# A change to a kernel

A Trainium2 kernel in raw Bass. Each change is traced through the code before it is run; then its result is given, and at the end why.

## The inputs

The reference program's inputs, by name, type and shape:

~~~text
x: float32 [1, 256, 256]
ctx_768: float32 [1, 4096, 192]
mask_1x1xSxS2_bk0: bool [1, 1, 256, 4096]
L0_xattn_ln_gamma: float32 [256]
L0_xattn_ln_beta: float32 [256]
L0_xattn_Wq: float32 [256, 1024]
L0_xattn_Wkv: float32 [192, 2048]
L0_xattn_Wo: float32 [1024, 256]
L0_xattn_bo: float32 [256]
L0_attn_Wqkv_w: float32 [768, 256]
L0_attn_Wqkv_b: float32 [768]
L0_attn_proj: float32 [24, 16]
L0_attn_out_w: float32 [256, 256]
L0_attn_out_b: float32 [256]
L0_ffn_w_q: float32 [2048, 256]
L0_ffn_keys: float32 [8, 64, 2, 128]
L0_ffn_expert_down: float32 [4096, 256]
L0_ffn_expert_up: float32 [4096, 256]
L0_ffn_norm_w: float32 [256]
L1_xattn_Wq: float32 [256, 256]
L1_xattn_bq: float32 [256]
L1_xattn_Wk: float32 [192, 256]
L1_xattn_bk: float32 [256]
L1_xattn_Wv: float32 [192, 256]
L1_xattn_bv: float32 [256]
L1_attn_wq: float32 [256, 256]
L1_attn_bq: float32 [256]
L1_attn_wk: float32 [256, 256]
L1_attn_bk: float32 [256]
L1_attn_wv: float32 [256, 256]
L1_attn_bv: float32 [256]
L1_attn_wo: float32 [256, 256]
L1_attn_bo: float32 [256]
L1_ffn_W_gate_router: float32 [256, 8]
L1_ffn_expert_bias: float32 [8]
L1_ffn_Wg: float32 [8, 256, 192]
L1_ffn_Wu: float32 [8, 256, 192]
L1_ffn_Wd: float32 [8, 192, 256]
L1_ffn_Wg_s: float32 [256, 192]
L1_ffn_Wu_s: float32 [256, 192]
L1_ffn_Wd_s: float32 [192, 256]
~~~

## The kernel

This version passes the check below. Parts that the changes do not touch are left out, as marked.

~~~python
from contextlib import ExitStack
import numpy as np
import concourse.bass as bass
from concourse import mybir
STAGES = 6
ACT = mybir.ActivationFunctionType
ALU = mybir.AluOpType
AX = mybir.AxisListType
F32 = mybir.dt.float32
F32R = mybir.dt.float32r
BF16 = mybir.dt.bfloat16
U32 = mybir.dt.uint32
I32 = mybir.dt.int32
U8 = mybir.dt.uint8
P = 128
T = 256
TT = T // P
D = 256
DC = D // P
# ... lines 20 to 22 left out
NBLK = S2 // BLK
# ... lines 24 to 26 left out
LH, LM = 16, 24
EXPERTS = 4096
ET = EXPERTS // P
EH, NK = 8, 64
GS = 16
FF, MOE = 192, 8
FALL = (MOE + 1) * FF
FT = (FALL + P - 1) // P
UNITS = 2 * S2 // 1024
COLUMNS = ["L0_xattn_ln_gamma", "L0_xattn_ln_beta", "L0_ffn_norm_w", "L1_xattn_bq", "L1_attn_bq", "L1_attn_bk"]
EPS_OF_NORM = [1e-5] * 4 + [1e-6] + [1e-5] * 3
ROWS = ["L0_xattn_bo", "L0_attn_v_b", "L0_attn_out_b", "L1_attn_bv", "L1_attn_bo"]
class Chain:
    def __init__(self, eng, sem):
        self.eng, self.sem, self.n = eng, sem, 0
    def __call__(self, ins):
        self.n += 1
        ins.then_inc(self.sem, 1)
        self.eng.wait_ge(self.sem, self.n)
def build(nc, a, out):
    with ExitStack() as ctx:
        def sb(name, shape, dt=F32):
            return ctx.enter_context(nc.sbuf_tensor(name, shape, dt))
        def at_end(name, shape, back):
            return nc.alloc_sbuf_tensor_at(name, shape, F32R, offset=nc.sbuf_base - 4 * back)
        def sem(name):
            return ctx.enter_context(nc.semaphore(name))
        bank = [ctx.enter_context(nc.psum_tensor(f"bank{i}", [P, 512], F32)) for i in range(8)]
        ident = sb("ident", [P, P])
        turns = sb("turns", [P, XH])
        ones = sb("ones", [P, P])
# ... lines 58 to 70 left out
            return columns[:, k:k + 1]
        def row(name):
            k = ROWS.index(name) * D
            return rows[0:1, k:k + D]
        region_a = sb("region_a", [P, 14336])
        keys_in_a = at_end("keys_in_a", [P, 8 * BLK], 14336)
        wkv_parts = at_end("wkv_parts", [P, 2048], 14336 - 8192 - 2048)
        region_g = sb("region_g", [P, 8192])
        def keys_of(h):
            if h < 8:
                return keys_in_a[:, h * BLK:(h + 1) * BLK]
            return keys_in_u[:, (h - 8) * BLK:(h - 7) * BLK] if h < XH - 1 else keys_in_qT[:, :]
        v_blk = region_a[:, 4096:8192].rearrange("p (t n) -> p t n", t=KT_PER)
        wkv = region_a[:, 8192:12288].rearrange("p (c n) -> p c n", c=2)
        wq = region_a[:, 12288:14336].rearrange("p (c n) -> p c n", c=2)
        o_acc = region_g[:, 0:2048].rearrange("p (t n) -> p t n", t=TT)
        prob = region_g[:, 2048:4096].rearrange("p (b t k) -> p b t k", b=2, t=TT)
        probT = region_g[:, 4096:6144].rearrange("p (b t k) -> p b t k", b=2, t=TT)
        mask_w = region_g[:, 6144:8192]
        oT = region_g[:, 2048:4096].rearrange("p (c n) -> p c n", c=8)
        wo = sb("wo", [P, 8, D])
        qT = sb("qT", [P, 8, T])
        keys_in_qT = at_end("keys_in_qT", [P, BLK], 8 * T)
        qT_flat = qT[:, :, :].rearrange("p m q -> p (m q)")
        region_u = sb("region_u", [P, 8192])
        keys_in_u = at_end("keys_in_u", [P, 7 * BLK], 8192 - 4224)
        region_d = sb("region_d", [P, 8192])
# ... lines 98 to 107 left out
        def part(region, at, size):
            return region[:, at:at + size]
# ... lines 110 to 113 left out
        fq = part(region_a, 4096, 1024).rearrange("p (t h m) -> p t h m", t=TT, h=LH)
        fk = part(region_a, 5120, 1024).rearrange("p (t h m) -> p t h m", t=TT, h=LH)
        fqT = part(region_a, 6144, 1024).rearrange("p (c n) -> p c n", c=4)
        fkT = part(region_a, 7168, 1024).rearrange("p (c n) -> p c n", c=4)
        mixed0 = part(region_a, 8192, 4096).rearrange("p (h i) -> p h i", h=LH)
        mixed1 = part(region_a, 12288, 2048).rearrange("p (h i) -> p h i", h=LH)
        s2 = part(region_g, 0, 1024).rearrange("p (b t k) -> p b t k", b=2, t=TT)
        p2 = part(region_g, 1024, 1024).rearrange("p (b t k) -> p b t k", b=2, t=TT)
        p2T = part(region_g, 2048, 1024).rearrange("p (b k) -> p b k", b=2)
        v2 = part(region_g, 3072, TT * LH * 32).rearrange("p (t h d) -> p t h d", t=TT, h=LH)
        lin = part(region_g, 4672, TT * D).rearrange("p (t h d) -> p t h d", t=TT, h=LH)
# ... lines 125 to 138 stand in the diff
        hidden = region_g[:, :].rearrange("p (h t) -> p h t", h=ET)
        hot_lo = part(region_a, 0, GS * P).bitcast(BF16).rearrange("p (b l s) -> p b l s", b=2, s=GS)
        hot_hi = part(region_a, 2048, 3 * GS * ET).bitcast(BF16).rearrange("p (b w h s) -> p b w h s", b=2, w=3, s=GS)
# ... lines 142 to 186 left out
        k5T = part(region_g, 512, 512).rearrange("p (c n) -> p c n", c=DC)
        v5 = part(region_g, 1024, 512).rearrange("p (t n) -> p t n", t=TT)
        s5 = part(region_g, 1536, 512).rearrange("p (t n) -> p t n", t=TT)
        p5 = part(region_g, 2048, 512).rearrange("p (t n) -> p t n", t=TT)
        p5T = part(region_g, 2560, 512)
        keep5 = part(region_g, 6016, 512).rearrange("p (t n) -> p t n", t=TT)
        fill5 = part(region_g, 6528, 512).rearrange("p (t n) -> p t n", t=TT)
        wg6 = part(region_u, 0, DC * FALL).rearrange("p (c n) -> p c n", c=DC)
        wu6 = part(region_u, DC * FALL, DC * FALL).rearrange("p (c n) -> p c n", c=DC)
        wd6 = part(region_a, 0, FT * D).rearrange("p (m n) -> p m n", m=FT)
        owner6 = part(region_a, FT * D, FALL)[0:MOE + 1]
        wr6 = part(region_a, FT * D + FALL, DC * MOE).rearrange("p (c n) -> p c n", c=DC)
        ebias6 = part(region_a, FT * D + FALL + 16, MOE)
        iota6 = part(region_a, FT * D + FALL + 24, MOE)
        silu6 = part(region_g, 0, 2 * T).rearrange("p (b n) -> p b n", b=2)
        h6 = part(region_g, 512, FT * T).rearrange("p (m n) -> p m n", m=FT)
        w6T = part(region_g, 512 + FT * T, T)[0:MOE + 1]
        r6 = sb("r6", [P, 6, TT, MOE + 1])
        r6_i = sb("r6_i", [P, TT, 8], U32)
        r6_s = sb("r6_s", [P, TT])
        qk_bias = sb("qk_bias", [P, 8])
        q_ls = sb("q_ls", [P, TT, LH])
        k_ls = sb("k_ls", [P, TT, LH])
        k_max = sb("k_max", [P, LH])
        k_stab = sb("k_stab", [P, LH])
        nm2 = sb("nm2", [P, TT, LH])
        sum2 = sb("sum2", [P, TT, LH])
# ... lines 214 to 232 left out
        x_in, weights_in, mask_in, small_in, wkv_in, wo_in = (
            sem(n) for n in ("x_in", "weights_in", "mask_in", "small_in", "wkv_in", "wo_in"))
        ctx_landed, ctx_free = sem("ctx_landed"), sem("ctx_free")
        dve_step, act_step = sem("dve_step"), sem("act_step")
        consts_set = sem("consts_set")
        blocks_seen, blocks_counted, range_set = sem("blocks_seen"), sem("blocks_counted"), sem("range_set")
        xn_ready, xnT_psum, xnT_ready = sem("xn_ready"), sem("xnT_psum"), sem("xnT_ready")
        q_psum, q_ready = sem("q_psum"), sem("q_ready")
        wkv_upper_set, wkv_split, ctx_split, q_split, q_twice, k_upper_set, k_split, ctx_upper_set = (
            sem(n) for n in ("wkv_upper_set", "wkv_split", "ctx_split", "q_split", "q_twice", "k_upper_set", "k_split",
                             "ctx_upper_set"))
        bias_ready, k_psum, v_psum, v_ready = (
            sem(n) for n in ("bias_ready", "k_psum", "v_psum", "v_ready"))
        s_ready, nm_blk_ready, nm_ready, diff_ready, prob_ready, alpha_ready = (
            sem(n) for n in ("s_ready", "nm_blk_ready", "nm_ready", "diff_ready", "prob_ready", "alpha_ready"))
        pT_psum, pT_ready0, pT_ready1, o_psum, o_added = (
            sem(n) for n in ("pT_psum", "pT_ready0", "pT_ready1", "o_psum", "o_added"))
        l_scaled, run_kept = sem("l_scaled"), sem("run_kept")
        o_normed, oT_psum, oT_ready, y_psum, x_ready = (
            sem(n) for n in ("o_normed", "oT_psum", "oT_ready", "y_psum", "x_ready"))
        var_ready, rstd_ready = sem("var_ready"), sem("rstd_ready")
        stored = sem("stored")
        late_w_in, ctxT_in, ctx_rows_in, masks5_in, moe_in, moe_small_in = (
            sem(n) for n in ("late_w_in", "ctxT_in", "ctx_rows_in", "masks5_in", "moe_in", "moe_small_in"))
        q4_psum, q4_ready, qk4_psum, qk4_ready = (
            sem(n) for n in ("q4_psum", "q4_ready", "qk4_psum", "qk4_ready"))
        s4_psum, nm4_ready, diff4_ready, p4_ready, alpha4_ready, p4T_psum, p4T_ready0, p4T_ready1, o4_psum, o4_added = (
            sem(n) for n in ("s4_psum", "nm4_ready", "diff4_ready", "p4_ready", "alpha4_ready", "p4T_psum",
                             "p4T_ready0", "p4T_ready1", "o4_psum", "o4_added"))
        v5_ready = sem("v5_ready")
        o4_normed, o4T_psum, o4T_ready, ones4_set = (
            sem(n) for n in ("o4_normed", "o4T_psum", "o4T_ready", "ones4_set"))
        qkv5_psum, qkv5_ready, s5_psum, s5_ready, p5_ready, p5T_psum, p5T_ready, o5_psum = (
            sem(n) for n in ("qkv5_psum", "qkv5_ready", "s5_psum", "s5_ready", "p5_ready", "p5T_psum", "p5T_ready",
                             "o5_psum"))
        router_psum, router_exp, w6_ready, w6T_psum, w6T_ready, gate_psum, up6_psum, silu_ready, h6_ready = (
            sem(n) for n in ("router_psum", "router_exp", "w6_ready", "w6T_psum", "w6T_ready", "gate_psum", "up6_psum",
                             "silu_ready", "h6_ready"))
        up_in = sem("up_in")
        sim_in, experts_in, wsim_psum, wsim_ready, iota_in = (
            sem(n) for n in ("sim_in", "experts_in", "wsim_psum", "wsim_ready", "iota_in"))
        sim_psum, down_psum, gelu_ready, chosen_ready, chosenT_psum = (
            sem(n) for n in ("sim_psum", "down_psum", "gelu_ready", "chosen_ready", "chosenT_psum"))
        hit_ready, hot_ready, mixw_psum, hidden_ready = (
            sem(n) for n in ("hit_ready", "hot_ready", "mixw_psum", "hidden_ready"))
        lin_in, norm_done = sem("lin_in"), sem("norm_done")
        qk2_psum, q2_ready, k2_ready, v2_psum, v2_ready = (
            sem(n) for n in ("qk2_psum", "q2_ready", "k2_ready", "v2_psum", "v2_ready"))
        fq_psum, fk_psum, k_maxed, k_stab_ready, fq_arg, fk_arg, fq_ready, fk_ready = (
            sem(n) for n in ("fq_psum", "fk_psum", "k_maxed", "k_stab_ready", "fq_arg", "fk_arg", "fq_ready", "fk_ready"))
        k2_diag_zero, k2_diag_in, fq_diag_zero, fq_diag_in, pvT_ready, hvT_ready, turned_psum = (
            sem(n) for n in ("k2_diag_zero", "k2_diag_in", "fq_diag_zero", "fq_diag_in", "pvT_ready", "hvT_ready",
                             "turned_psum"))
        s2_psum, s2_ready, p2_ready, p2T_psum, p2T_ready, pv2_psum = (
            sem(n) for n in ("s2_psum", "s2_ready", "p2_ready", "p2T_psum", "p2T_ready", "pv2_psum"))
        fT_psum, fqT_ready, fkT_ready, mix_psum, mix_ready, hv_psum = (
            sem(n) for n in ("fT_psum", "fqT_ready", "fkT_ready", "mix_psum", "mix_ready", "hv_psum"))
        gap_ready, gap_exp, att_ready, attT_psum, attT_ready = (
            sem(n) for n in ("gap_ready", "gap_exp", "att_ready", "attT_psum", "attT_ready"))
# ... lines 292 to 302 left out
        def layer_norm(dve, step, src, dst, after=None, meanwhile=None):
# ... lines 304 to 309 left out
            nc.vector.tensor_scalar(var[:, :], mv[:, :, 1], EPS_OF_NORM[norms[0]], None, ALU.add).then_inc(var_ready, 1)
# ... lines 311 to 347 left out
        def _(sp):
# ... lines 349 to 351 left out
            sp.dma_start(ident[:, :], a["ident"]).then_inc(small_in, 16)
# ... lines 353 to 361 left out
            first = sp.value_load(rng_i[0:1, 0:1], min_val=0, max_val=NBLK - 1)
# ... lines 363 to 368 left out
            with sp.Fori(0, n_blocks) as i:
                sp.wait_ge(ctx_free, i + 1)
                load_block(within(sp, first + i))
            sp.dma_start(wo[:, :, :], a["Wo"].rearrange("(c p) n -> p c n", p=P)).then_inc(wo_in, 16)
            for dst, name in ((wqk2, "wqk2"), (wv2, "wv2"), (wo2, "wo2")):
                sp.dma_start(dst, a[name].rearrange("(c p) n -> p c n", p=P)).then_inc(lin_in, 16)
            for dst, name in ((proj, "proj"), (minus_half, "minus_half"), (mixT, "mixT"), (qk_bias[:, :], "qk_bias")):
# ... lines 376 to 406 stand in the diff
                sp.dma_start(wq4, a["wq4"].rearrange("(c p) n -> p c n", p=P)).then_inc(late_w_in, 16)
                sp.dma_start(wk4T, a["wk4T"].rearrange("(c p) n -> p c n", p=P)).then_inc(late_w_in, 16)
# ... lines 409 to 414 left out
            if STAGES >= 5:
                for w, name in enumerate(("wq5", "wk5", "wv5", "wo5")):
                    sp.dma_start(w5[:, w], a[name].rearrange("(c p) n -> p c n", p=P)).then_inc(late_w_in, 16)
                sp.wait_ge(x_ready, 3)
                sp.dma_start(keep5, a["keep5"].rearrange("p (t n) -> p t n", t=TT)).then_inc(masks5_in, 16)
                sp.dma_start(fill5, a["fill5"].rearrange("p (t n) -> p t n", t=TT)).then_inc(masks5_in, 16)
            if STAGES >= 6:
                sp.dma_start(wr6, a["wr6"].rearrange("(c p) n -> p c n", p=P)).then_inc(moe_small_in, 16)
                sp.dma_start(ebias6, a["ebias6"].partition_broadcast(P)).then_inc(moe_small_in, 16)
                sp.dma_start(iota6, a["iota"][:, 0:MOE]).then_inc(moe_small_in, 16)
                sp.dma_start(owner6, a["owner6"]).then_inc(moe_small_in, 16)
# ... lines 426 to 429 left out
                sp.dma_start(wd6[0:FALL - full * P, full], a["wd6"][full * P:FALL]).then_inc(moe_in, 16)
            sp.wait_ge(x_ready, STAGES)
# ... lines 432 to 434 left out
        def _(pe):
# ... lines 436 to 529 left out
            for t in range(TT):
                dst = bank[4][:, t * D:(t + 1) * D]
                nc.tensor.matmul(dst, lhsT=ones[0:1, :], rhs=row("L0_xattn_bo"), start=True, stop=False)
                for c in range(8):
                    mm = nc.tensor.matmul(dst, lhsT=oT[:, c, t * P:(t + 1) * P], rhs=wo[:, c, :],
                                          start=False, stop=c == 7)
# ... lines 536 to 544 stand in the diff
                                          lhsT=wqk2[:, c, m * P:(m + 1) * P], rhs=xnT[:, c, :],
                                          start=c == 0, stop=c == DC - 1)
                if m % 2:
                    mm.then_inc(qk2_psum, 1)
            for t in range(TT):
                dst = bank[6][:, t * D:(t + 1) * D]
                nc.tensor.matmul(dst, lhsT=ones[0:1, :], rhs=row("L0_attn_v_b"), start=True, stop=False)
# ... lines 552 to 555 left out
            for x2, sq, ready, psum, first in ((q2T, q2sq, q2_ready, fq_psum, 0), (k2T, k2sq, k2_ready, fk_psum, 2)):
                pe.wait_ge(ready, 5)
# ... lines 558 to 566 left out
            def scores2(h):
                if h >= 2:
                    pe.wait_ge(s2_ready, h - 1)
# ... lines 570 to 572 left out
                mm.then_inc(s2_psum, 1)
            def turn2(h):
# ... lines 575 to 577 left out
                for j in range(TT):
                    for t in range(TT):
                        mm = nc.tensor.transpose(bank[6 + h % 2][:, (2 * j + t) * P:(2 * j + t + 1) * P],
                                                 p2[:, h % 2, t, j * P:(j + 1) * P], ident[:, :])
                mm.then_inc(p2T_psum, 1)
            def head_rows(banks, h):
                return banks[h // 8][32 * (h % 4):32 * (h % 4) + 32, (h // 4 % 2) * T:(h // 4 % 2 + 1) * T]
            def values2(h):
                pe.wait_ge(p2T_ready, h + 1)
                for j in range(TT):
# ... lines 588 to 593 stand in the diff
                if h < LH:
                    scores2(h)
                if 1 <= h <= LH:
# ... lines 597 to 615 stand in the diff
                    pe.wait_ge(mix_ready, 3 * (c - 1))
                for k in range(2):
                    nc.tensor.matmul(bank[own[k]][:, :], lhsT=fkT[:, c, 0:P],
                                     rhs=fq_diag[:, c, 2 * k:2 * k + 2, :].rearrange("p g n -> p (g n)"),
                                     start=True, stop=True).then_inc(mix_psum, 1)
                nc.tensor.matmul(bank[own[2]][:, :], lhsT=fkT[:, c, P:T], rhs=fq_diag[:, c, :, P:T],
                                 start=True, stop=True).then_inc(mix_psum, 1)
# ... lines 623 to 629 left out
            def turn_back(src, first):
                for t in range(TT):
                    for c in range(4):
                        mm = nc.tensor.transpose(bank[first + t][:, c * P:(c + 1) * P], src[:, c, t * P:(t + 1) * P],
                                                 ident[:, :])
# ... lines 635 to 640 stand in the diff
            products(3)
            mixed_values(2)
            turn_back(pvT, 6)
            mixed_values(3)
            pe.wait_ge(hvT_ready, 2)
            turn_back(hvT, 0)
# ... lines 647 to 663 stand in the diff
                        mm = nc.tensor.matmul(bank[2 + 2 * t + half][:, :], lhsT=xnT[:, c, t * P:(t + 1) * P],
                                              rhs=w_sim[:, c, half * 512:(half + 1) * 512],
                                              start=c == 0, stop=c == DC - 1)
                    mm.then_inc(sim_psum, 1)
            pe.wait_ge(experts_in, 32)
# ... lines 669 to 817 left out
            pe.wait_ge(moe_small_in, 64)
# ... lines 819 to 826 left out
            def gate_and_up(m):
# ... lines 828 to 836 left out
                        mm.then_inc(psum, 1)
                if m == 0:
                    pe.wait_ge(w6_ready, 1)
                    for t in range(TT):
                        mm = nc.tensor.transpose(bank[2][0:MOE + 1, t * P:(t + 1) * P], r6[:, 5, t, :], ident[:, :])
                    mm.then_inc(w6T_psum, 1)
                    pe.wait_ge(w6T_ready, 1)
                mm = nc.tensor.matmul(bank[5 + m % 2][0:n, T:2 * T], lhsT=owner6[:, m * P:m * P + n], rhs=w6T,
                                      start=True, stop=True)
                mm.then_inc(up6_psum, 1)
            def down(m):
                n = rows_of(m)
                pe.wait_ge(h6_ready, m + 1)
                for t in range(TT):
                    mm = nc.tensor.matmul(bank[(7, 0)[t]][:, 0:D], lhsT=h6[0:n, m, t * P:(t + 1) * P],
                                          rhs=wd6[0:n, m, :], start=m == 0, stop=m == FT - 1)
                if m == FT - 1:
# ... lines 854 to 860 left out
        def _(act):
# ... lines 862 to 867 left out
            for j in range(4):
                two = slice(2 * j, 2 * j + 2)
                act.wait_ge(q_psum, j + 1)
                nc.scalar.activation(qT[:, two, :], bank[2 + j][:, :].rearrange("p (m q) -> p m q", m=2),
                                     ACT.Copy, scale=XD ** -0.5).then_inc(q_ready, 1)
# ... lines 873 to 875 left out
                for s in range(2):
                    own, other = slice(64 * s, 64 * s + 64), slice(64 * (1 - s), 64 * (1 - s) + 64)
                    nc.scalar.copy(q_upper[other, two, s, :], qT[own, two, :]).then_inc(q_twice, 1)
            act.wait_ge(range_set, 1)
            n_blocks = act.value_load(rng_i[0:1, 1:2], min_val=1, max_val=NBLK)
            with act.Fori(0, n_blocks) as i:
                base = act.snap(i * XH)
                base8 = act.snap(i * 8)
                for j in range(8):
# ... lines 885 to 888 left out
                    nc.scalar.copy(keys_of(2 * j + 1)[64:128], bank[2 * (j % 2)][64:128, :]).then_inc(k_upper_set, 1)
# ... lines 890 to 902 left out
                def copy_pT(h):
# ... lines 904 to 906 left out
                    nc.scalar.copy(probT[:, h % 2, 1, :], bank[5][:, :]).then_inc(pT_ready1, 1)
# ... lines 908 to 912 left out
            for j in range(0, 4, 2):
                act.wait_ge(oT_psum, j + 1)
                nc.scalar.copy(oT[:, 2 * j:2 * j + 2, :],
                               bank[j][:, :].rearrange("p (m q) -> p m q", m=2)).then_inc(oT_ready, 1)
# ... lines 917 to 922 stand in the diff
                act.wait_ge(qk2_psum, 3 + m // 2)
                ins = nc.scalar.activation(k2T[:, m, :], bank[4 + m // 2][:, (m % 2) * T:(m % 2 + 1) * T], ACT.Identity,
# ... lines 925 to 934 stand in the diff
                    act.wait_ge(p2T_psum, h - 1)
                for t in range(TT):
                    nc.scalar.activation(p2[:, h % 2, t, :], s2[:, h % 2, t, :], ACT.Exp, scale=-1.0,
                                         bias=nm2[:, t, h:h + 1], accum_out=sum2[:, t, h:h + 1]).then_inc(p2_ready, 1)
            def copy_p2T(h):
# ... lines 940 to 942 left out
                nc.scalar.copy(p2T[:, h % 2, :], bank[6 + h % 2][:, :]).then_inc(p2T_ready, 1)
            def two_chunks(b):
                return bank[b][:, :].rearrange("p (c n) -> p c n", c=2)
            for h in range(LH + 1):
                if h < LH:
# ... lines 948 to 962 stand in the diff
                act.wait_ge(hv_psum, 2 * k + 2)
                nc.scalar.copy(hvT[:, 2 * k:2 * k + 2, :], two_chunks((3, 5)[k])).then_inc(hvT_ready, 1)
            act.wait_ge(attT_psum, 1)
            nc.scalar.copy(attT[:, 0, :], bank[0][:, 0:T]).then_inc(attT_ready, 1)
            if STAGES < 3:
# ... lines 968 to 977 stand in the diff
            for b in range(ET // 2):
                act.wait_ge(down_psum, b + 1)
# ... lines 980 to 982 left out
            if STAGES < 4:
# ... lines 984 to 986 left out
            nc.scalar.copy(xnT[:, 0, :], bank[0][:, 0:T]).then_inc(xnT_ready, 1)
            act.wait_ge(qk4_psum, 1)
            nc.scalar.copy(qk_a, bank[3][:, 0:T]).then_inc(qk4_ready, 1)
# ... lines 990 to 1000 left out
            def copy_p4T(u):
# ... lines 1002 to 1004 left out
                nc.scalar.copy(p4T[:, u % 2, 0:512], bank[4][:, :]).then_inc(p4T_ready0, 1)
# ... lines 1006 to 1011 left out
            nc.scalar.copy(o4T_a, bank[0][:, 0:T]).then_inc(o4T_ready, 1)
# ... lines 1013 to 1016 left out
            nc.scalar.copy(xnT[:, 0, :], bank[0][:, 0:T]).then_inc(xnT_ready, 1)
            act.wait_ge(qkv5_psum, 2)
            for m in range(DC):
                nc.scalar.activation(k5T[:, m, :], bank[4][:, m * T:(m + 1) * T], ACT.Identity,
                                     bias=column("L1_attn_bk", m)).then_inc(qkv5_ready, 1)
# ... lines 1022 to 1026 left out
            nc.scalar.copy(attT[:, 0, :], bank[2][:, 0:T]).then_inc(attT_ready, 1)
# ... lines 1028 to 1031 left out
            nc.scalar.copy(xnT[:, 0, :], bank[0][:, 0:T]).then_inc(xnT_ready, 1)
# ... lines 1033 to 1042 left out
        def _(dve):
            step = Chain(dve, dve_step)
            nc.vector.memset(ones[:, :], 1.0).then_inc(consts_set, 1)
# ... lines 1046 to 1078 left out
            nc.vector.tensor_scalar(xnT[:, 1, :], bank[7][:, 0:T], column("L0_xattn_ln_gamma", 1), column("L0_xattn_ln_beta", 1),
                                    ALU.mult, ALU.add).then_inc(xnT_ready, 1)
            dve.wait_ge(wkv_upper_set, 1)
            nc.vector.tensor_copy(wkv_parts[0:64], wkv[0:64, 1, :]).then_inc(wkv_split, 1)
            nc.vector.tensor_tensor(wkv_parts[64:128], wkv[64:128, 1, :], wkv_upper.bitcast(F32),
                                    ALU.subtract).then_inc(wkv_split, 1)
# ... lines 1085 to 1092 left out
            first = dve.value_load(rng_i[0:1, 0:1], min_val=0, max_val=NBLK - 1)
            n_blocks = dve.value_load(rng_i[0:1, 1:2], min_val=1, max_val=NBLK)
            mask_b = mask_w.bitcast(U8).rearrange("p (t k) -> p t k", t=TT)
            with dve.Fori(0, n_blocks) as i:
# ... lines 1097 to 1104 left out
                nc.vector.tensor_scalar(bias_h[:, :, :], mask_b[:, :, bass.ds(at, BLK)], -1.0, -MASKED,
                                        ALU.add, ALU.mult).then_inc(bias_ready, 1)
# ... lines 1107 to 1113 left out
                def maxima(h):
# ... lines 1115 to 1125 left out
                    nc.vector.tensor_tensor(m_diff[:, h, :], nm_new[:, h, :], nm_run[:, h, :],
                                            ALU.subtract).then_inc(diff_ready, 1)
# ... lines 1128 to 1148 left out
                nc.vector.tensor_tensor(l_run[:, :, :], l_run[:, :, :], alpha[:, :, :], ALU.mult).then_inc(l_scaled, 1)
# ... lines 1150 to 1168 left out
            nc.vector.tensor_tensor(x_res[:, :, :], x_res[:, :, :],
                                    bank[4][:, :].rearrange("p (t d) -> p t d", t=TT), ALU.add).then_inc(x_ready, 1)
            dve.wait_ge(x_ready, 1)
# ... lines 1172 to 1181 left out
            for m in range(4):
                dve.wait_ge(qk2_psum, 1 + m // 2)
                nc.vector.tensor_scalar(q2T[:, m, :], bank[2 + m // 2][:, (m % 2) * T:(m % 2 + 1) * T], 0.5,
                                        qk_bias[:, m:m + 1], ALU.mult, ALU.add).then_inc(q2_ready, 1)
            dve.wait_ge(q2_ready, 4)
            nc.vector.tensor_tensor(q2sq, q2T, q2T, ALU.mult).then_inc(q2_ready, 1)
# ... lines 1188 to 1192 left out
            for t in range(TT):
                dve.wait_ge(fq_psum, t + 1)
                step(nc.vector.tensor_reduce(q_ls[:, t, :], features(t), AX.X, ALU.max))
                nc.vector.tensor_tensor(fq[:, t, :, 0:LM], features(t),
                                        q_ls[:, t, :].unsqueeze(2).to_broadcast([P, LH, LM]), ALU.subtract
                                        ).then_inc(fq_arg, 1)
            for t in range(TT):
                dve.wait_ge(fk_psum, t + 1)
# ... lines 1201 to 1204 left out
            for t in range(TT):
                nc.vector.tensor_tensor(fk[:, t, :, 0:LM], features(2 + t),
                                        k_stab[:, :].unsqueeze(2).to_broadcast([P, LH, LM]), ALU.subtract
                                        ).then_inc(fk_arg, 1)
            for h in range(LH):
                dve.wait_ge(s2_psum, h + 1)
                if h >= 2:
                    dve.wait_ge(p2_ready, 2 * h - 2)
                for t in range(TT):
                    ins = nc.vector.tensor_tensor_reduce(s2[:, h % 2, t, :], bank[4 + h % 2][:, t * T:(t + 1) * T],
# ... lines 1215 to 1224 stand in the diff
            ins.then_inc(gap_ready, 1)
            for c in range(4):
                own = (6, 7, 2) if c % 2 == 0 else (0, 1, 4)
                for k in range(2):
                    dve.wait_ge(mix_psum, 3 * c + k + 1)
# ... lines 1230 to 1233 left out
                dve.wait_ge(mix_psum, 3 * c + 3)
# ... lines 1235 to 1239 left out
            dve.wait_ge(p2_ready, 2 * LH)
# ... lines 1241 to 1264 left out
            nc.vector.tensor_tensor(x_res[:, :, :], x_res[:, :, :],
                                    bank[2][:, :].rearrange("p (t d) -> p t d", t=TT), ALU.add).then_inc(x_ready, 1)
            dve.wait_ge(x_ready, 2)
# ... lines 1268 to 1279 left out
            for t in range(TT):
                nc.vector.tensor_scalar(xn[:, t], xn[:, t], rstd[:, t:t + 1], None, ALU.mult).then_inc(xn_ready, 1)
# ... lines 1282 to 1370 left out
            nc.vector.tensor_tensor(x_res[:, :, :], x_res[:, :, :],
                                    bank[6][:, :].rearrange("p (t d) -> p t d", t=TT), ALU.add).then_inc(x_ready, 1)
            dve.wait_ge(x_ready, 3)
# ... lines 1374 to 1385 left out
            for m in range(DC):
                nc.vector.tensor_scalar(q4T[:, m, :], bank[2][:, m * T:(m + 1) * T], column("L1_xattn_bq", m), None,
                                        ALU.add).then_inc(q4_ready, 1)
# ... lines 1389 to 1409 left out
            def add_values4(u):
# ... lines 1411 to 1413 left out
                nc.vector.scalar_tensor_tensor(o4[:, t, :], o4[:, t, :], alpha4[:, u:u + 1], bank[6 + u % 2][:, 0:CD],
                                               ALU.mult, ALU.add).then_inc(o4_added, 1)
# ... lines 1416 to 1432 left out
            for t in range(TT):
                nc.vector.tensor_scalar(o4[:, t, :], o4[:, t, :], l4[:, t:t + 1], None, ALU.mult).then_inc(o4_normed, 1)
# ... lines 1435 to 1437 left out
            nc.vector.tensor_tensor(x_res[:, :, :], x_res[:, :, :],
                                    bank[2][:, :].rearrange("p (t d) -> p t d", t=TT), ALU.add).then_inc(x_ready, 1)
            dve.wait_ge(x_ready, 4)
# ... lines 1441 to 1446 left out
            for m in range(DC):
                nc.vector.tensor_scalar(q5T[:, m, :], bank[3][:, m * T:(m + 1) * T], column("L1_attn_bq", m),
                                        D ** -0.5, ALU.add, ALU.mult).then_inc(qkv5_ready, 1)
# ... lines 1450 to 1467 left out
            nc.vector.tensor_tensor(x_res[:, :, :], x_res[:, :, :],
                                    bank[4][:, :].rearrange("p (t d) -> p t d", t=TT), ALU.add).then_inc(x_ready, 1)
            dve.wait_ge(x_ready, 5)
            if STAGES < 6:
                return
            layer_norm(dve, step, x_res, xn, after=xn_ready)
            nc.vector.memset(r6[:, 5, :, MOE:MOE + 1], 1.0)
            dve.wait_ge(moe_small_in, 64)
            dve.wait_ge(xnT_psum, 6)
            nc.vector.tensor_copy(xnT[:, 1, :], bank[1][:, 0:T]).then_inc(xnT_ready, 1)
            dve.wait_ge(router_exp, 1)
            score, biased, best2, chosen1, weight = (r6[:, k, :, 0:MOE] for k in (0, 1, 2, 3, 5))
            step(nc.vector.tensor_scalar(score, score, 1.0, None, ALU.add))
            step(nc.vector.reciprocal(score, score))
            step(nc.vector.tensor_tensor(biased, score, ebias6.unsqueeze(1).to_broadcast([P, TT, MOE]), ALU.add))
# ... lines 1483 to 1492 left out
            for t in range(TT):
                ins = nc.vector.scalar_tensor_tensor(chosen1[:, t], iota6, best2[:, t, 1:2], chosen1[:, t],
                                                     ALU.is_equal, ALU.add)
            step(ins)
            step(nc.vector.tensor_tensor(chosen1, chosen1, score, ALU.mult))
            step(nc.vector.tensor_reduce(r6_s[:, :], chosen1, AX.X, ALU.add))
            step(nc.vector.tensor_scalar(r6_s[:, :], r6_s[:, :], 1e-20, None, ALU.add))
            step(nc.vector.reciprocal(r6_s[:, :], r6_s[:, :]))
            for t in range(TT):
                ins = nc.vector.tensor_scalar(weight[:, t], chosen1[:, t], r6_s[:, t:t + 1], None, ALU.mult)
            ins.then_inc(w6_ready, 1)
            dve.wait_ge(w6T_psum, 1)
            nc.vector.tensor_copy(w6T, bank[2][0:MOE + 1, 0:T]).then_inc(w6T_ready, 1)
            for m in range(FT):
                n = min(P, FALL - m * P)
                dve.wait_ge(up6_psum, m + 1)
                dve.wait_ge(silu_ready, m + 1)
                step(nc.vector.tensor_tensor(h6[0:n, m, :], bank[5 + m % 2][0:n, 0:T], silu6[0:n, m % 2, :], ALU.mult))
                nc.vector.tensor_tensor(h6[0:n, m, :], bank[5 + m % 2][0:n, T:2 * T], h6[0:n, m, :], ALU.mult
# ... lines 1512 to 1515 left out
            ins.then_inc(x_ready, 1)
        @block.gpsimd
        def _(pool):
            pool.wait_ge(q_split, 8)
            for s in range(2):
                own, other = slice(64 * s, 64 * s + 64), slice(64 * (1 - s), 64 * (1 - s) + 64)
                for half in (own, other):
                    nc.gpsimd.tensor_tensor(q_rest[half, :, s, :], qT[own, :, :], q_upper[own, :, s, :].bitcast(F32),
                                            ALU.subtract).then_inc(q_twice, 1)
            if STAGES < 2:
# ... lines 1526 to 1539 stand in the diff
    f = {k: np.asarray(v) for k, v in i.items()}
    f["L0_attn_v_b"] = f["L0_attn_Wqkv_b"][2 * D:]
    wqk = np.zeros((D, 2 * LH, 32), np.float32)
    wqk[:, :, :16] = f["L0_attn_Wqkv_w"][:2 * D].T.reshape(D, 2 * LH, 16)
    bqk = np.zeros((2 * LH, 32), np.float32)
    bqk[:, :16] = f["L0_attn_Wqkv_b"][:2 * D].reshape(2 * LH, 16)
# ... lines 1546 to 1552 left out
    a = {
# ... lines 1554 to 1565 left out
        "wk4T": np.concatenate([f["L1_xattn_Wk"].T, f["L1_xattn_bk"][:, None]], axis=1),
        "wv4": np.concatenate([f["L1_xattn_Wv"], f["L1_xattn_bv"][None]], axis=0),
        "wq5": f["L1_attn_wq"], "wk5": f["L1_attn_wk"], "wv5": f["L1_attn_wv"], "wo5": f["L1_attn_wo"],
        "wr6": f["L1_ffn_W_gate_router"], "ebias6": f["L1_ffn_expert_bias"],
        "wg6": np.concatenate([f["L1_ffn_Wg"].transpose(1, 0, 2).reshape(D, -1), f["L1_ffn_Wg_s"]], axis=1),
        "wu6": np.concatenate([f["L1_ffn_Wu"].transpose(1, 0, 2).reshape(D, -1), f["L1_ffn_Wu_s"]], axis=1),
        "wd6": np.concatenate([f["L1_ffn_Wd"].reshape(-1, D), f["L1_ffn_Wd_s"]], axis=0),
        "keep5": by_tile(key > query + 1), "fill5": by_tile(np.where(key > query + 1, 0, -1e9)),
        "owner6": (np.arange(FALL)[None] // FF == np.arange(MOE + 1)[:, None]).astype(np.float32),
        "iota": np.tile(np.arange(P, dtype=np.float32), (P, 1)),
        "minus_half": minus_half.reshape(P, P),
        "band": by_tile(np.where(window, 0, -10000.0)),
        "mixT": np.concatenate([mixT[:P], mixT[P:, P:]], axis=1),
        "ident": np.eye(P, dtype=np.float32),
        "block_numbers": np.stack([np.arange(NBLK) - NBLK, np.arange(NBLK) + 1]).astype(np.float32),
# ... lines 1581 to 1594 left out
~~~

## The check

Each version is built for the chip and then run in the instruction-level simulator with its race detector on. The run must end, and the outputs must be finite and agree with the reference within bounds. A version can fail by a data race, a semaphore race, a deadlock, NaN or inf, wrong values, a read of memory that it has not written, or a refusal by the build. The simulator fills memory that was never written with NaN and refuses most reads of bytes that still belong to an earlier tile.

## Change 1, to the kernel above

~~~diff
--- before.py
+++ after.py
@@ -125,14 +125,13 @@
         pvT = part(region_g, 5184, 1024).rearrange("p (c n) -> p c n", c=4)
         hvT = part(region_g, 6208, 1024).rearrange("p (c n) -> p c n", c=4)
         k2_diag = part(region_a, 8192, 4096).rearrange("p (c g n) -> p c g n", c=4, g=4)
-        fq_diag = part(region_a, 0, 4096).rearrange("p (c g n) -> p c g n", c=4, g=4)
+        fq_diag = part(region_d, 0, 4096).rearrange("p (c g n) -> p c g n", c=4, g=4)
         att = part(region_g, 4160, TT * D).rearrange("p (t h d) -> p t h d", t=TT, h=LH)
         att_flat = part(region_g, 4160, TT * D).rearrange("p (t n) -> p t n", t=TT)
         attT = sb("attT", [P, DC, T])
         ctx_b_upper = at_end("ctx_b_upper", [P, BLK], DC * T)
-        w_q_half = [t.rearrange("p (g d) -> p g d", g=EH) for t in (
-            qT_flat, wo[:, :, :].rearrange("p c n -> p (c n)"))]
-        keysT = part(region_u, 4224, 1024)
+        w_q3 = part(region_d, 0, 4096).rearrange("p (g d) -> p g d", g=2 * EH)
+        keysT = part(region_d, 4096, 1024)
         downT = region_d[:, :].rearrange("p (c e) -> p c e", c=DC)
         up = region_u[:, :].rearrange("p (h d) -> p h d", h=ET)
         w_sim = sb("w_sim", [P, DC, 2 * EH * NK])
@@ -376,31 +375,28 @@
                 sp.dma_start(dst, a[name]).then_inc(lin_in, 16)
             sp.dma_start(band, a["band"].rearrange("p (t k) -> p t k", t=TT)).then_inc(lin_in, 16)
             if STAGES >= 3:
-                w_q = a["w_q"].rearrange("(g p) d -> p g d", p=P)
                 sp.wait_ge(o_normed, 1)
+                sp.dma_start(w_q3, a["w_q"].rearrange("(g p) d -> p g d", p=P)).then_inc(sim_in, 16)
                 sp.dma_start(keysT, a["keysT"]).then_inc(sim_in, 16)
-                sp.dma_start(w_q_half[0], w_q[:, 0:EH]).then_inc(sim_in, 16)
-                sp.wait_ge(x_ready, 1)
-                sp.dma_start(w_q_half[1], w_q[:, EH:2 * EH]).then_inc(sim_in, 16)
-                for c in range(DC):
-                    sp.dma_start(downT[:, c], a["downT"][c * P:(c + 1) * P]).then_inc(experts_in, 16)
             if STAGES >= 2:
                 sp.wait_ge(k2_diag_zero, 1)
                 sp.wait_ge(k2_ready, 4)
                 for g in range(4):
                     own = slice(32 * g, 32 * g + 32)
                     sp.dma_start(k2_diag[own, :, g, :], k2T[own, :, :]).then_inc(k2_diag_in, 16)
-                sp.wait_ge(fq_diag_zero, 2)
+                sp.wait_ge(fq_diag_zero, 1)
                 sp.wait_ge(fqT_ready, 2)
                 for g in range(4):
                     own = slice(32 * g, 32 * g + LM)
                     sp.dma_start(fq_diag[own, :, g, :], fqT[own, :, :]).then_inc(fq_diag_in, 16)
             if STAGES >= 3:
+                sp.wait_ge(mix_psum, 12)
+                for c in range(DC):
+                    sp.dma_start(downT[:, c], a["downT"][c * P:(c + 1) * P]).then_inc(experts_in, 16)
+            if STAGES >= 3:
                 sp.wait_ge(x_ready, 2)
                 sp.dma_start(iota, a["iota"]).then_inc(iota_in, 16)
                 for c in range(2):
-                    if c == 1:
-                        sp.wait_ge(wsim_psum, 4)
                     sp.dma_start(up[:, c * 16:(c + 1) * 16], a["up"].rearrange("(h l) d -> l h d", l=P)[:, c * 16:(c + 1) * 16]
                                  ).then_inc(up_in, 16)
             if STAGES >= 4:
@@ -536,9 +532,18 @@
             mm.then_inc(y_psum, 1)
             if STAGES < 2:
                 return
+            pe.wait_ge(sim_in, 32)
+            for c in range(DC):
+                for g in range(2 * EH):
+                    mm = nc.tensor.matmul(bank[(3, 5, 6, 7)[2 * c + g // EH]][:, (g % EH) * NK:(g % EH + 1) * NK],
+                                          lhsT=w_q3[:, g, c * P:(c + 1) * P], rhs=keysT[:, g * NK:(g + 1) * NK],
+                                          start=True, stop=True)
+                    if g % EH == EH - 1:
+                        mm.then_inc(wsim_psum, 1)
             turn_xn(pe, 2, (bank[0], bank[1]))
             pe.wait_ge(lin_in, 128)
             pe.wait_ge(xnT_ready, 4)
+            pe.wait_ge(wsim_ready, 4)
             for m in range(8):
                 for c in range(DC):
                     mm = nc.tensor.matmul(bank[2 + m // 2][:, (m % 2) * T:(m % 2 + 1) * T],
@@ -588,6 +593,15 @@
                     mm = nc.tensor.matmul(head_rows((bank[2], bank[3]), h), lhsT=v2[:, j, h, :],
                                           rhs=p2T[:, h % 2, j * T:(j + 1) * T], start=j == 0, stop=j == TT - 1)
                 mm.then_inc(pv2_psum, 1)
+            def turn_features(f):
+                for c in range(4):
+                    for t in range(TT):
+                        mm = nc.tensor.transpose(bank[c // 2][:, (c % 2) * T + t * P:(c % 2) * T + (t + 1) * P],
+                                                 f[:, t, 4 * c:4 * c + 4, :].rearrange("p h m -> p (h m)"), ident[:, :])
+                    if c % 2:
+                        mm.then_inc(fT_psum, 1)
+            pe.wait_ge(fq_ready, 2)
+            turn_features(fq)
             pe.wait_ge(v2_ready, 1)
             pe.wait_ge(k2_diag_in, 64)
             for h in range(LH + 2):
@@ -597,19 +611,15 @@
                     turn2(h - 1)
                 if h == 2:
                     pe.wait_ge(fk_arg, 2)
+                if h == 3:
+                    pe.wait_ge(fk_ready, 2)
+                    pe.wait_ge(fqT_ready, 2)
+                    turn_features(fk)
                 if h >= 2:
                     values2(h - 2)
-            for f, ready, banks in ((fq, fq_ready, (0, 1)), (fk, fk_ready, (4, 5))):
-                pe.wait_ge(ready, 2)
-                for c in range(4):
-                    for t in range(TT):
-                        mm = nc.tensor.transpose(bank[banks[c // 2]][:, (c % 2) * T + t * P:(c % 2) * T + (t + 1) * P],
-                                                 f[:, t, 4 * c:4 * c + 4, :].rearrange("p h m -> p (h m)"), ident[:, :])
-                    if c % 2:
-                        mm.then_inc(fT_psum, 1)
             pe.wait_ge(fq_diag_in, 64)
             pe.wait_ge(fkT_ready, 2)
-            pe.wait_ge(pvT_ready, 2)
+            pe.wait_ge(pvT_ready, 1)
             def products(c):
                 own = (6, 7, 2) if c % 2 == 0 else (0, 1, 4)
                 if c >= 2:
@@ -635,6 +645,7 @@
                 mm.then_inc(turned_psum, 1)
             products(0)
             products(1)
+            pe.wait_ge(pvT_ready, 2)
             mixed_values(0)
             products(2)
             mixed_values(1)
@@ -647,17 +658,8 @@
             turn_and_project(pe, 1, att_flat, (bank[0], bank[1]), wo2, row("L0_attn_out_b"), bank[2])
             if STAGES < 3:
                 return
-            pe.wait_ge(sim_in, 48)
-            for c in range(DC):
-                for g in range(2 * EH):
-                    mm = nc.tensor.matmul(bank[3 + 2 * c + g // EH][:, (g % EH) * NK:(g % EH + 1) * NK],
-                                          lhsT=w_q_half[g // EH][:, g % EH, c * P:(c + 1) * P],
-                                          rhs=keysT[:, g * NK:(g + 1) * NK], start=True, stop=True)
-                    if g % EH == EH - 1:
-                        mm.then_inc(wsim_psum, 1)
             turn_xn(pe, 3, (bank[0], bank[1]))
             pe.wait_ge(xnT_ready, 6)
-            pe.wait_ge(wsim_ready, 4)
             for t in range(TT):
                 for half in range(2):
                     for c in range(DC):
@@ -917,6 +919,10 @@
             if STAGES < 2:
                 return
             rstd_by_exp(act, 3)
+            for k in range(4):
+                act.wait_ge(wsim_psum, k + 1)
+                nc.scalar.copy(w_sim[:, k // 2, (k % 2) * 512:(k % 2 + 1) * 512], bank[(3, 5, 6, 7)[k]][:, :]
+                               ).then_inc(wsim_ready, 1)
             act.wait_ge(xnT_psum, 2)
             nc.scalar.copy(xnT[:, 0, :], bank[0][:, 0:T]).then_inc(xnT_ready, 1)
             for m in range(4):
@@ -925,10 +931,18 @@
                                            bias=qk_bias[:, 4 + m:5 + m], scale=0.5).then_inc(k2_ready, 1)
             act.wait_ge(k2_ready, 4)
             nc.scalar.activation(k2sq, k2T, ACT.Square).then_inc(k2_ready, 1)
-            for arg, ready, f in ((fq_arg, fq_ready, fq), (fk_arg, fk_ready, fk)):
+            def exp_features(arg, ready, f):
                 for t in range(TT):
                     act.wait_ge(arg, t + 1)
                     nc.scalar.activation(f[:, t, :, 0:LM], f[:, t, :, 0:LM], ACT.Exp).then_inc(ready, 1)
+            def copy_features(first, fT, ready):
+                for k in range(2):
+                    act.wait_ge(fT_psum, first + k)
+                    nc.scalar.activation(fT[:, 2 * k:2 * k + 2, :], bank[k][:, :].rearrange("p (c n) -> p c n", c=2),
+                                         ACT.Copy, bias=1e-4).then_inc(ready, 1)
+            exp_features(fq_arg, fq_ready, fq)
+            copy_features(1, fqT, fqT_ready)
+            exp_features(fk_arg, fk_ready, fk)
             def exps2(h):
                 act.wait_ge(s2_ready, h + 1)
                 if h >= 2:
@@ -948,15 +962,13 @@
                     exps2(h)
                 if h >= 1:
                     copy_p2T(h - 1)
+                if h == 4:
+                    copy_features(3, fkT, fkT_ready)
                 if h == LH // 2 + 2:
                     act.wait_ge(pv2_psum, LH // 2)
                     nc.scalar.copy(pvT[:, 0:2, :], two_chunks(2)).then_inc(pvT_ready, 1)
             act.wait_ge(pv2_psum, LH)
             nc.scalar.copy(pvT[:, 2:4, :], two_chunks(3)).then_inc(pvT_ready, 1)
-            for k in range(2):
-                act.wait_ge(fT_psum, 3 + k)
-                nc.scalar.activation(fkT[:, 2 * k:2 * k + 2, :], two_chunks(4 + k), ACT.Copy, bias=1e-4
-                                     ).then_inc(fkT_ready, 1)
             act.wait_ge(gap_ready, 1)
             nc.scalar.activation(stat[:, 1], stat[:, 0], ACT.Exp, scale=-1.0).then_inc(gap_exp, 1)
             for k in range(2):
@@ -968,10 +980,6 @@
                 return
             rstd_by_exp(act, 4)
             rstd_by_exp(act, 5)
-            for k in range(4):
-                act.wait_ge(wsim_psum, k + 1)
-                nc.scalar.copy(w_sim[:, k // 2, (k % 2) * 512:(k % 2 + 1) * 512], bank[3 + k][:, :]
-                               ).then_inc(wsim_ready, 1)
             act.wait_ge(xnT_psum, 3)
             nc.scalar.activation(xnT[:, 0, :], bank[0][:, 0:T], ACT.Copy, scale=column("L0_ffn_norm_w", 0)
                                  ).then_inc(xnT_ready, 1)
@@ -1215,10 +1223,6 @@
                                                          band[:, t, :], -1.0, 3e38, ALU.add, ALU.min,
                                                          accum_out=nm2[:, t, h:h + 1])
                 ins.then_inc(s2_ready, 1)
-            for k in range(2):
-                dve.wait_ge(fT_psum, 1 + k)
-                nc.vector.tensor_scalar(fqT[:, 2 * k:2 * k + 2, :], bank[k][:, :].rearrange("p (c n) -> p c n", c=2),
-                                        1e-4, None, ALU.add).then_inc(fqT_ready, 1)
             step(nc.vector.tensor_tensor(stat[:, 0], nm2[:, :, :], q_ls[:, :, :], ALU.add))
             for t in range(TT):
                 ins = nc.vector.tensor_tensor(stat[:, 0, t], stat[:, 0, t], k_stab[:, :], ALU.add)
@@ -1526,14 +1530,12 @@
                 return
             pool.wait_ge(x_ready, 1)
             nc.gpsimd.memset(part(region_a, 8192, 4096), 0.0).then_inc(k2_diag_zero, 1)
+            if STAGES >= 3:
+                pool.wait_ge(wsim_psum, 4)
+            nc.gpsimd.memset(part(region_d, 0, 4096), 0.0).then_inc(fq_diag_zero, 1)
             pool.wait_ge(k_maxed, 1)
             nc.gpsimd.partition_all_reduce(k_stab[:, :], k_max[:, :], P, bass.bass_isa.ReduceOp.max
                                            ).then_inc(k_stab_ready, 1)
-            pool.wait_ge(fk_psum, 2)
-            nc.gpsimd.memset(part(region_a, 2048, 2048), 0.0).then_inc(fq_diag_zero, 1)
-            pool.wait_ge(s2_psum, LH)
-            pool.wait_ge(k2_diag_in, 64)
-            nc.gpsimd.memset(part(region_a, 0, 2048), 0.0).then_inc(fq_diag_zero, 1)
 def by_tile(m):
     return m.astype(np.float32).reshape(TT, P, T).transpose(1, 0, 2).reshape(P, -1)
 def laid_out(i):
~~~

### Trace

1. The diff, hunk by hunk.
 - Views: `fq_diag` goes from region_a 0:4096 to region_d 0:4096. `w_q_half` (qT, wo) becomes `w_q3` at region_d 0:4096. `keysT` goes from region_u 4224 to region_d 4096:5120.
 - SP: both stage-3 key loads follow `o_normed` 1. `downT` moves behind `mix_psum` 12. `fq_diag_zero` is awaited at 1, and the `wsim_psum` wait before the second `up` half goes.
 - PE: the wsim matmuls move ahead of `turn_xn(pe, 2, ...)` into banks 3, 5, 6, 7. The turn of fq moves before the head loop and that of fk to h == 3, both in banks 0 and 1. The `pvT_ready` wait is split.
 - ACT: the wsim copies move up. ACT now makes fqT, and makes fkT at h == 4.
 - DVE: loses the fqT copy. Pool: one memset of region_d 0:4096 after `wsim_psum` 4.

2. `sim_in`. SP issues `w_q3` and `keysT`, 16 each, total 32. PE has `pe.wait_ge(sim_in, 32)`, so both must have landed in full. Shapes: w_q3 is 16 × 256 = 4096 and keysT 16 × 64 = 1024. For g = 15, `keysT[:, 960:1024]` is in range.

3. Do the new loads hit live stage-1 data in region_d? Lines 98 to 107 are left out, so its tenants are unseen. The load follows `o_normed` 1, which DVE gives after the attention values are accumulated, so score and value matmuls have completed. The old code put `keysT` and `w_q_half[0]` over the keys area under this same wait. What remains in stage 1 reads, among others, o_acc, oT, wo and ident, printed as living elsewhere. Nothing printed puts a late reader in region_d. Stage-2 tenants cannot be there either: the old downT filled all 8192 words from `x_ready` 1.

4. Are banks 3, 5, 6, 7 free for wsim? The Wo projection reads oT from banks 0 to 3 after they were copied, so bank 3 was read. Bank 5 held probabilities, read by `copy_pT`; banks 6 and 7 are not named for stage-1 values in printed lines, but all value adds precede o_normed. Bank 4, which DVE is adding into x_res, is not in the tuple. Each matmul is its own start=True group, so clearing the bank's bits loses no partial sum, by the Trainium skill's PSUM page.

5. Do the copies match? k = 0..3 reads `bank[(3, 5, 6, 7)[k]]` into `w_sim[:, k // 2, (k % 2) * 512:...]`. PE writes index 2c + g // 8, so k = 3 is c = 1, g = 8..15. That agrees. PE then has `pe.wait_ge(wsim_ready, 4)` before qk2 writes banks 2 to 5 and v writes bank 6, which closes the bank reuse. Could this cycle? ACT first does `rstd_by_exp(act, 3)`, fed by DVE from y_psum, given before wsim. After the copies ACT waits `xnT_psum` 2, given by turn_xn before PE reaches the wsim_ready wait. No cycle.

6. Is w_sim safe to write this early? It is `sb("w_sim", ...)`. An alias at its end could sit in lines 142 to 186; unseen. The printed stage-2 names are in region_a, region_d, region_g, region_u or their own tensors. Stage 1 is over by var_ready of norm 3.

7. Pool: `wsim_psum` 4 means PE read w_q3 completely, then the memset of 0:4096, then `fq_diag_zero` 1. k_stab waits behind it in Pool's queue; wsim_psum does not depend on k_stab. SP copies fqT rows 32g..32g+24 after `fq_diag_zero` 1 and `fqT_ready` 2. The rest stays zero. A single increment means 1 is the whole memset.

8. fq turn. Do banks 0 and 1 still hold unread features? `fq_ready` 2 comes from ACT after `fq_arg` 2, which DVE gives after reading features(0) and (1). The wait `if h == 2: fk_arg 2` before values2 in banks 2 and 3 agrees with matmul firsts 0 and 2. fq_arg needs only fq_psum, issued earlier on PE. fqT at region_a 6144: is it free so early? The old memsets awaited fk_psum for 2048:4096 and the last score for 0:2048, which places q2T, k2T and squares below 4096; fq and fk fill 4096:6144. fqT and fkT follow those without overlap.

 The pads of fq, columns 24 to 31, are read by this transpose. Their writer is unprinted and Pool's printed list has none; the DVE lines before the features are left out. Nothing moved it.

9. Order on ACT: exp fq, copy_features(1), exp fk, heads. copy_features(1) waits `fT_psum` 1 and 2, fed by turn_features(fq), which needs just fq_ready. PE's next waits are v2_ready and k2_diag_in 64; SP issues k2_diag before it waits on fqT. DVE's fk_arg needs k_stab from Pool, which is past its memset. No cycle.

10. Head loop. h = 0: scores2(0). h = 2: scores2(2), turn2(1), fk_arg, values2(0). h = 3: scores2(3), turn2(2) with ACT's exps2(2), then `fk_ready` 2, set before ACT enters its loop, and `fqT_ready` 2, so banks 0 and 1 are free. fT_psum becomes 4. ACT h = 4: exps2(4) needs scores2(4), which PE issues right after its h = 3 body; copy_p2T(3) needs turn2(3) at PE h = 4; then `fT_psum` 3 and 4 are already given. A middle trip, h = 10, has ACT wait `pv2_psum` 8, from values2(7) at PE h = 9. At h = 17 PE does values2(15). It closes with no cross wait on fkT inside the loop.

11. Products. `fq_diag_in` 64 and `fkT_ready` 2 free banks 0 and 1. products(0) writes 6, 7, 2: banks 6 and 7 were copied, since values2(15) awaited p2T_ready 16; bank 2 holds heads 0 to 7, copied by the first `pvT_ready`. products(1) writes 0, 1, 4; bank 4's last score was read by DVE before p2 of that head. Bank 3, still being copied, is untouched until mixed_values(0), behind the new `pe.wait_ge(pvT_ready, 2)`. Bank 5's last score is read before p2T_ready 16, too.

12. downT overwrites region_d. mix_psum totals 4 × 3 = 12, and SP waits 12, so all fq_diag reads are complete; keysT's reads came before wsim_psum 4. experts_in is 2 × 16 = 32, awaited as 32. `up` over region_u follows `x_ready` 2, after stage 2's last weight reads, and keysT is no longer there. Thus the removed wsim wait guards nothing now.

13. k2_diag is overwritten by mixed0 after mix_psum, behind all scores in PE order. The old region_a 0:4096 needs no zeros now; hot_lo and hot_hi come in stage 3, long after q2T and k2T were read. fqT by `ACT.Copy, bias=1e-4` computes what DVE's add did, in the form fkT already had, from PSUM to SBUF.

14. Weighing: no fault follows from the printed lines. The riskiest access is the w_q3 load into region_d at `o_normed` 1, whose earlier tenants are unseen; `sp.wait_ge(o_normed, 1)` orders it after the attention matmuls. Next is fq_diag's reuse, closed by `pool.wait_ge(wsim_psum, 4)` and `sp.wait_ge(mix_psum, 12)`. The forecast is a pass.

Verdict before the run: it passes the check (chance of passing: 84 in 100).

### Result

The version failed with a data race.

~~~text
RaceCondition: Single-core race (core 0)
READ(nm2) without proper synchronization with prior op WRITE(nm2) which is DVE instruction #514, but this READ is only synchronized with DVE instructions through #513.
Prior Instruction I-3388 : DVE TENSOR_TENSOR_REDUCE_ADD_MIN wait:S[p2_ready]>=26 out=[dt.float32@region_g_set:[[8192, 128], [1, 256]], dt.float32@nm2_set+14:[[32, 128], [1, 1]]] in=[dt.float32@bank4_set:[[512, 128], [1, 256]], dt.float32@region_u_set+3328:[[8192, 128], [1, 256]], 300000000000000000000000000000000000000, -1] isa_opcode=174 verify=True op_name=TENSOR_TENSOR_REDUCE_ADD_MIN rd1_en=True subdim=0 shape=CustomDveShape.TTSS imm2=0.0 row=1 perf_max=0 stateful=False 
Current Instruction I-3394 : DVE TensorTensor out=[dt.float32@stat_set:[[128, 128], [1, 32]]] in=[dt.float32@nm2_set:[[32, 128], [1, 32]], dt.float32@q_ls_set:[[32, 128], [1, 32]]] op=AluOpType.add  update:S[dve_step]++1
~~~

## Why change 1 failed

Another version passed the same check. Against the failing version (the hunks that bear on the fault; 9 others are left out):

~~~diff
--- before.py
+++ after.py
@@ -1223,6 +1228,7 @@
                                                          band[:, t, :], -1.0, 3e38, ALU.add, ALU.min,
                                                          accum_out=nm2[:, t, h:h + 1])
                 ins.then_inc(s2_ready, 1)
+            dve.wait_ge(s2_ready, LH)
             step(nc.vector.tensor_tensor(stat[:, 0], nm2[:, :, :], q_ls[:, :, :], ALU.add))
             for t in range(TT):
                 ins = nc.vector.tensor_tensor(stat[:, 0, t], stat[:, 0, t], k_stab[:, :], ALU.add)
~~~

The change deletes DVE's fqT copy and, with it, `dve.wait_ge(fT_psum, 1 + k)`. The next instruction reads all of nm2: `step(nc.vector.tensor_tensor(stat[:, 0], nm2[:, :, :], q_ls[:, :, :], ALU.add))`. DVE's last wait is then `dve.wait_ge(p2_ready, 2 * h - 2)` at h = 15, value 28. ACT reaches 28 after `exps2(13)`, which waited for `s2_ready` 14, so DVE's writes are covered through h = 13: instruction #513. Instruction #514 writes `nm2_set+14`, which is t = 0, h = 14. It and the three writes after it are uncovered.

In the passing kernel PE signalled `fT_psum` only after `values2(15)`, behind `p2T_ready` 16, hence `p2_ready` 32 and `s2_ready` 16. That wait ordered nm2 indirectly.

The repair's `dve.wait_ge(s2_ready, LH)` waits for the t = 1 write of h = 15 itself, so it is a cure. The rule is in the message and on the Trainium skill's VectorE page: DRAIN does not make a same-engine read after write safe. The named write has three DVE ops between it and the read, and one intervening op removed the staleness measured there. The accumulator write of h = 15, t = 1 is directly before the read, so a chip can likely read `nm2[:, 1, 15]` stale (not run).

The trace in hindsight. Step 1 noted "DVE: loses the fqT copy", yet no step listed the wait that left with it. Step 13 returned to the copy only for its arithmetic: "computes what DVE's add did". Step 9 followed ACT, PE, Pool and SP for cycles and never walked DVE past its head loop. What was assumed is that a wait removed with its own consumer protected nothing else.

The diff's context line shows `stat[:, 0], nm2[:, :, :]` directly after the deleted block, and the loop above shows `accum_out=nm2[:, t, h:h + 1]` with `ins.then_inc(s2_ready, 1)` that DVE never awaits. Counting `2 * h - 2` at h = 15 gives 28 of 32, which leaves heads 14 and 15 open.

Step 14's "no fault follows from the printed lines" is therefore false. The space, bank and cycle counts of the other steps agree with the printed code.

To carry over. When a block moves to another engine, list each wait deleted with it and check whether the next instructions on the old engine relied on it, including for reads of that engine's own recent writes such as `accum_out` columns.
